# A change to a kernel

A Trainium2 kernel in raw Bass. Each change is traced through the code before it is run; then its result is given, and at the end why.

## The inputs

The reference program's inputs, by name, type and shape:

~~~text
x: float32 [32, 64, 128]
ctx_1024: float32 [32, 64, 128]
mask_1x1xSxS2_bk0: bool [1, 1, 64, 64]
L0_attn_W_Q: float32 [128, 128]
L0_attn_W_K: float32 [128, 128]
L0_attn_W_V: float32 [128, 128]
L0_attn_W_O: float32 [128, 128]
L0_xattn_Wq: float32 [128, 128]
L0_xattn_bq: float32 [128]
L0_xattn_Wk: float32 [128, 128]
L0_xattn_bk: float32 [128]
L0_xattn_Wv: float32 [128, 128]
L0_xattn_bv: float32 [128]
L0_xattn_Wo: float32 [128, 128]
L0_xattn_bo: float32 [128]
L0_ffn_W_in: float32 [2040, 128]
L0_ffn_b_in: float32 [2040]
L0_ffn_W_out: float32 [128, 2040]
~~~

## The kernel

This version passes the check below.

~~~python
from contextlib import ExitStack
import numpy as np
import concourse.bass as bass
from concourse import mybir
F32 = mybir.dt.float32
F32R = mybir.dt.float32r
BF16 = mybir.dt.bfloat16
U8 = mybir.dt.uint8
ACT = mybir.ActivationFunctionType
ALU = mybir.AluOpType
AX_X = mybir.AxisListType.X
P = 128
D = 128
H = 16
HD = D // H
S = 64
B = 32
QUADS = B // 4
GROUPS = 4
TREES = 8
NODES = 255
INNER = 127
UNITS = 2 * TREES
CHUNKS = 4
CT = B * S // CHUNKS
BY_DVE = (13, 15)
SPLIT = 3
EPS = 1e-5
NEG = -1e30
def build(nc, io):
    with ExitStack() as ctx:
        def sb(name, shape, dt=F32):
            return ctx.enter_context(nc.sbuf_tensor(name, shape, dt))
        def bank(name):
            return ctx.enter_context(nc.psum_tensor(name, [P, 512], F32))
        def sem(name):
            return ctx.enter_context(nc.semaphore(name))
        x = sb("x", [P, QUADS, 2, D])
        ident = sb("ident", [P, P])
        ident16 = sb("ident16", [P, P], BF16)
        twice16 = sb("twice16", [P, P], BF16)
        w_qk = sb("w_qk", [P, 2, 2 * D])
        w_v = sb("w_v", [P, 2, 2, D // 2])
        w_o = sb("w_o", [P, 2, D])
        b_qk = sb("b_qk", [P, 2 * D])
        b_v = sb("b_v", [P, D])
        b_o = sb("b_o", [P, D])
        rope_cos = sb("rope_cos", [P, 2, 2, 2 * D])
        rope_sin = sb("rope_sin", [P, 2, 2, 2 * D])
        causal = sb("causal", [P, S], BF16)
        bias_a = sb("bias_a", [P, H, S], BF16)
        bias_b = sb("bias_b", [P, H, S], BF16)
        mask32 = sb("mask32", [P, S // 4], mybir.dt.int32)
        w_in = sb("w_in", [P, TREES * NODES])
        w_out = sb("w_out", [P, UNITS, D])
        b_in = sb("b_in", [P, UNITS])
        ancestor = sb("ancestor", [P, NODES], BF16)
        wanted = sb("wanted", [P, 2])
        head_mask = sb("head_mask", [P, 4])
        half = sb("half", [P, 4])
        stats = sb("stats", [P, 4, 6])
        mean_var = sb("mean_var", [P, 4, 2])
        var_eps = sb("var_eps", [P, 4])
        rstd = sb("rstd", [P, 4])
        carrier = sb("carrier", [P, 1])
        prime = sb("prime", [P, 2])
        silu_first = sb("silu_first", [P, 1])
        warm = sb("warm", [P, 512], BF16)
        xn = sb("xn", [P, 2, 2, D])
        ctx_in = sb("ctx_in", [P, 2, 2, D])
        xT = sb("xT", [P, 2, 4 * D])
        qk = sb("qk", [P, 2, 2, 2 * D])
        rot_a = sb("rot_a", [P, 2, 2 * D])
        rot_b = sb("rot_b", [P, 2, 2 * D])
        qk_rot = sb("qk_rot", [P, 2, 2, 2 * D])
        kT = sb("kT", [P, 2, 4, 2, P])
        qT = sb("qT", [P, 2, 2, P])
        v_blk = sb("v_blk", [P, 2, 4, H // 2, 2, HD + 1])
        row_max = sb("row_max", [P, GROUPS, 8])
        shifted = sb("shifted", [P, GROUPS, 512])
        prob = sb("prob", [P, GROUPS, 512])
        inv_sum = sb("inv_sum", [P, 2 * H])
        o = sb("o", [P, 2, D])
        oT = sb("oT", [P, 2, P])
        xn_f = sb("xn_f", [P, 4, D])
        xf_h = sb("xf_h", [P, CHUNKS, CT], F32R)
        xf_l = sb("xf_l", [P, CHUNKS, CT], F32R)
        w_in_h = sb("w_in_h", [P, TREES * NODES], F32R)
        w_in_l = sb("w_in_l", [P, TREES * NODES], F32R)
        w_out_h = sb("w_out_h", [P, UNITS, D], F32R)
        w_out_l = sb("w_out_l", [P, UNITS, D], F32R)
        act_r = sb("act_r", [P, 8, CT])
        dec_r = sb("dec_r", [P, 4, CT], BF16)
        pick_r = sb("pick_r", [P, 4, CT])
        pick_h = sb("pick_h", [P, 4, CT], F32R)
        pick_l = sb("pick_l", [P, 4, CT], F32R)
        yT = sb("yT", [P, CT])
        score_bank = [bank(f"score{j}") for j in range(GROUPS)]
        turn_bank = [bank(f"turn{j}") for j in range(2)]
        misc_bank = bank("misc")
        pv_bank = bank("pv")
        x_in = [sem("x_in0"), sem("x_in1")]
        const_in = [sem(f"const_in{i}") for i in range(5)]
        ctx_got = [sem("ctx_got0"), sem("ctx_got1")]
        out_done = sem("out_done")
        stats_part = sem("stats_part")
        mean_done = sem("mean_done")
        eps_added = sem("eps_added")
        xn_done = sem("xn_done")
        bo_added = sem("bo_added")
        v_init = sem("v_init")
        mask_done = sem("mask_done")
        qk_got = sem("qk_got")
        v_got = sem("v_got")
        max_done = sem("max_done")
        shift_done = sem("shift_done")
        inv_done = sem("inv_done")
        o_done = sem("o_done")
        x_new = sem("x_new")
        pool_init = sem("pool_init")
        rstd_done = sem("rstd_done")
        rot_done = sem("rot_done")
        rope_done = sem("rope_done")
        first_rope = sem("first_rope")
        warm_init = sem("warm_init")
        xT_ready = sem("xT_ready")
        qk_ready = sem("qk_ready")
        v_ready = sem("v_ready")
        kq_ready = sem("kq_ready")
        score_ready = sem("score_ready")
        turn_ready = sem("turn_ready")
        pv_ready = sem("pv_ready")
        oT_ready = sem("oT_ready")
        proj_ready = sem("proj_ready")
        xT_got = sem("xT_got")
        kq_got = sem("kq_got")
        exp_done = sem("exp_done")
        oT_got = sem("oT_got")
        f_xT_ready = sem("f_xT_ready")
        f_xh_done = sem("f_xh_done")
        f_xl_done = sem("f_xl_done")
        w_high = sem("w_high")
        w_low = sem("w_low")
        logit_ready = sem("logit_ready")
        act_done = sem("act_done")
        dec_done = sem("dec_done")
        count_ready = sem("count_ready")
        picked = sem("picked")
        pick_high = sem("pick_high")
        pick_low = sem("pick_low")
        pick_low_dve = sem("pick_low_dve")
        y_ready = sem("y_ready")
        yT_got = sem("yT_got")
        y_turned = sem("y_turned")
        block = ctx.enter_context(nc.Block())
        def at_least(n, least):
            return not isinstance(n, int) or n >= least
        def unit(c, u):
            return c * UNITS + u
        def rows(u):
            return INNER if u % 2 == 0 else P
        @block.sync
        def _(sp):
            x_view = io["x"].rearrange("(n t p) d -> p n t d", p=P, t=2)
            ctx_view = io["ctx"].rearrange("(n t p) d -> n p t d", p=P, t=2)
            sp.dma_start(x[:, 0:2], x_view[:, 0:2]).then_inc(x_in[0], 16)
            sp.dma_start(ident[:, :], io["ident"]).then_inc(const_in[0], 16)
            sp.dma_start(w_qk[:, :, :], io["w_qk"]).then_inc(const_in[0], 16)
            for t in range(2):
                sp.dma_start(rope_cos[:, :, t, :], io["cos"]).then_inc(const_in[1], 16)
                sp.dma_start(rope_sin[:, :, t, :], io["sin"]).then_inc(const_in[1], 16)
            sp.dma_start(w_v[:, :, :, :], io["w_v"]).then_inc(const_in[2], 16)
            sp.dma_start(head_mask[:, :], io["head_mask"]).then_inc(const_in[2], 16)
            sp.dma_start(ident16[:, :], io["ident16"]).then_inc(const_in[2], 16)
            sp.dma_start(causal[:, :], io["causal"]).then_inc(const_in[2], 16)
            sp.dma_start(w_o[:, :, :], io["w_o"]).then_inc(const_in[2], 16)
            sp.dma_start(x[:, 2:QUADS], x_view[:, 2:QUADS]).then_inc(x_in[1], 16)
            sp.dma_start(mask32[S:P, :], io["mask"]).then_inc(const_in[3], 16)
            sp.dma_start(twice16[:, :], io["twice16"]).then_inc(const_in[3], 16)
            sp.dma_start(bias_a[:, :, :], io["bias_a"]).then_inc(const_in[3], 16)
            sp.dma_start(bias_b[0:S, :, :], io["bias_b"]).then_inc(const_in[3], 16)
            sp.dma_start(b_qk[:, :], io["b_qk"].partition_broadcast(P)).then_inc(const_in[3], 16)
            sp.dma_start(b_v[:, :], io["b_v"].partition_broadcast(P)).then_inc(const_in[3], 16)
            sp.dma_start(b_o[:, :], io["b_o"].partition_broadcast(P)).then_inc(const_in[3], 16)
            sp.dma_start(w_in[:, :], io["w_in"]).then_inc(const_in[4], 16)
            sp.dma_start(w_out[:, :, :], io["w_out"]).then_inc(const_in[4], 16)
            sp.dma_start(b_in[:, :], io["b_in"]).then_inc(const_in[4], 16)
            sp.dma_start(ancestor[0:INNER, :], io["ancestor"]).then_inc(const_in[4], 16)
            sp.dma_start(wanted[:, :], io["wanted"]).then_inc(const_in[4], 16)
            with sp.Fori(0, QUADS // 2) as half_q:
                for p in range(2):
                    q = half_q * 2 + p
                    sp.wait_ge(xT_ready, q + QUADS - 1)
                    sp.dma_start(ctx_in[:, p], ctx_view[q]).then_inc(ctx_got[p], 16)
            out_view = io["out"].rearrange("(c t p) d -> c p t d", p=P, t=4)
            xc = x[:, :, :, :].rearrange("p (c a) t d -> p c (a t) d", a=2)
            with sp.Fori(0, CHUNKS) as c:
                sp.wait_ge(x_new, c + 2 * QUADS + 2)
                sp.dma_start(out_view[c], xc[:, c]).then_inc(out_done, 16)
            sp.wait_ge(out_done, 16 * CHUNKS)
        @block.tensor
        def _(pe):
            mm = nc.tensor.matmul
            def turn_kq(n, p):
                if at_least(n, 1):
                    pe.wait_ge(rope_done, n + 1)
                else:
                    pe.wait_ge(first_rope, 1)
                pe.wait_ge(v_got, n + 1)
                for half_, c0 in enumerate((D, 0)):
                    for t in range(2):
                        c = (2 * half_ + t) * P
                        last = nc.tensor.transpose(misc_bank[:, c:c + P], qk_rot[:, p, t, c0:c0 + D], ident[:, :])
                last.then_inc(kq_ready, 1)
            def turn_x(n, p, cross, bank=misc_bank):
                pe.wait_ge(xn_done, n + 1)
                if at_least(n, 2):
                    pe.wait_ge(kq_got, n)
                for t in range(2):
                    last = nc.tensor.transpose(bank[:, t * P:(t + 1) * P], xn[:, p, t, :], ident[:, :])
                if cross:
                    pe.wait_ge(ctx_got[p], n * 8 - 8 * (QUADS + p) + 16)
                    for t in range(2):
                        last = nc.tensor.transpose(bank[:, (2 + t) * P:(3 + t) * P],
                                                   ctx_in[:, p, t, :], ident[:, :])
                last.then_inc(xT_ready, 1)
            def project_qk(n, p, cross, bank=misc_bank):
                pe.wait_ge(xT_got, n + 1)
                for t in range(2):
                    at = bank[:, t * 2 * D:(t + 1) * 2 * D]
                    if cross:
                        mm(at[:, 0:D], xT[:, p, t * P:(t + 1) * P], w_qk[:, 1, 0:D], start=True, stop=True)
                        last = mm(at[:, D:2 * D], xT[:, p, (2 + t) * P:(3 + t) * P], w_qk[:, 1, D:2 * D],
                                  start=True, stop=True)
                    else:
                        last = mm(at, xT[:, p, t * P:(t + 1) * P], w_qk[:, 0, :], start=True, stop=True)
                last.then_inc(qk_ready, 1)
            def project_v(n, p, cross, bank=misc_bank):
                pe.wait_ge(qk_got, n + 1)
                for b in range(4):
                    c = (2 * P if cross else 0) + b * S
                    for a in range(2):
                        last = mm(bank[S * a:S * a + S, b * S:(b + 1) * S], xT[:, p, c:c + S],
                                  w_v[:, int(cross), a, :], start=True, stop=True)
                last.then_inc(v_ready, 1)
            def biases(cross, groups):
                for j in groups:
                    out = score_bank[j]
                    if cross:
                        both = out[:, :].rearrange("p (t i k) -> p t i k", t=2, i=4)
                        for k, table in enumerate((bias_a, bias_b)):
                            bias = table[:, 4 * j:4 * j + 4, :].unsqueeze(1).to_broadcast([P, 2, 4, S])
                            mm(both, twice16[:, :], bias, start=(k == 0), stop=False, skip_group_check=True)
                    else:
                        mm(out[:, :].rearrange("p (a k) -> p a k", k=S), ident16[:, :],
                           causal[:, :].unsqueeze(1).to_broadcast([P, 8, S]), start=True, stop=False,
                           skip_group_check=True)
            def scores(n, p, groups):
                if groups[0] == 0:
                    pe.wait_ge(kq_got, n + 1)
                for t in range(2):
                    for j in groups:
                        r = slice(32 * j, 32 * j + 32)
                        for b in range(2):
                            last = mm(score_bank[j][S * b:S * b + S, t * 256:(t + 1) * 256],
                                      qT[r, p, t, S * b:S * b + S], kT[r, p, :, t, S * b:S * b + S],
                                      start=False, stop=True, skip_group_check=True)
                        if t == 1:
                            last.then_inc(score_ready, 1)
            def turn_scores(s, j):
                pe.wait_ge(shift_done, s * 4 + j + 1)
                if j >= 2:
                    pe.wait_ge(exp_done, s * 4 + j - 1)
                for c in range(4):
                    last = nc.tensor.transpose(turn_bank[j % 2][:, c * P:(c + 1) * P],
                                               shifted[:, j, c * P:(c + 1) * P], ident[:, :])
                last.then_inc(turn_ready, 1)
            def attend(s, p, j):
                pe.wait_ge(exp_done, s * 4 + j + 1)
                if j == 0:
                    pe.wait_ge(x_new, s + 1)
                for t in range(2):
                    for m in range(2):
                        pair = 2 * j + m
                        c = (t * 8 + pair) * 2 * (HD + 1)
                        for b in range(2):
                            q0 = (2 * t + m) * P + S * b
                            last = mm(pv_bank[S * b:S * b + S, c:c + 2 * (HD + 1)], prob[:, j, q0:q0 + S],
                                      v_blk[:, p, 2 * t + b, pair, :, :].rearrange("p a e -> p (a e)"), start=True, stop=True)
                if j == 3:
                    last.then_inc(pv_ready, 1)
            def turn_o(s):
                pe.wait_ge(o_done, s + 1)
                for t in range(2):
                    last = nc.tensor.transpose(pv_bank[:, t * P:(t + 1) * P], o[:, t, :], ident[:, :])
                last.then_inc(oT_ready, 1)
            def project_o(s, cross):
                pe.wait_ge(oT_got, s + 1)
                for t in range(2):
                    last = mm(pv_bank[:, t * D:(t + 1) * D], oT[:, t, :], w_o[:, int(cross), :],
                              start=True, stop=True)
                last.then_inc(proj_ready, 1)
            def step(s, p, c0, c1, c2):
                attends, scoring, projects = c0 is not None, c1 is not None, c2 is not None
                if attends:
                    turn_scores(s, 0)
                    turn_scores(s, 1)
                if scoring:
                    turn_kq(s + 1, 1 - p)
                if attends:
                    attend(s, p, 0)
                    for j in range(2, 4):
                        turn_scores(s, j)
                        attend(s, p, j - 1)
                if scoring:
                    biases(c1, (0,))
                if attends:
                    attend(s, p, 3)
                if projects:
                    turn_x(s + 2, p, c2)
                if scoring:
                    biases(c1, (1, 2) if c1 else (1, 2))
                if projects:
                    project_qk(s + 2, p, c2)
                if scoring:
                    scores(s + 1, 1 - p, (0, 1))
                if attends:
                    turn_o(s)
                if scoring:
                    biases(c1, (3,))
                if projects:
                    project_v(s + 2, p, c2)
                if attends:
                    project_o(s, c0)
                if scoring:
                    scores(s + 1, 1 - p, (2, 3))
            def f_turn_x(c):
                pe.wait_ge(xn_done, c + 2 * QUADS + 1)
                if isinstance(c, int):
                    pe.wait_ge(kq_got, 2 * QUADS)
                for t in range(4):
                    last = nc.tensor.transpose(misc_bank[:, t * P:(t + 1) * P], xn_f[:, t, :], ident[:, :])
                last.then_inc(f_xT_ready, 1)
            def logits(c, u):
                if u >= 2 or at_least(c, 1):
                    pe.wait_ge(act_done, unit(c, u - 1))
                r, n0 = rows(u), (u % UNITS // 2) * NODES + (u % 2) * INNER
                for k, (w, v) in enumerate(((w_in_h, xf_h), (w_in_h, xf_l), (w_in_l, xf_h))):
                    last = mm(score_bank[u % 2][0:r, :], w[:, n0:n0 + r], v[:, c + u // UNITS, :], start=(k == 0), stop=(k == 2))
                last.then_inc(logit_ready, 1)
            count_bank = [score_bank[2], score_bank[3], turn_bank[0], turn_bank[1]]
            def counts(c, u):
                pe.wait_ge(dec_done, c * TREES + u // 2 + 1)
                r, n0 = rows(u), (u % 2) * INNER
                mm(count_bank[u % 4][0:r, :], ancestor[0:INNER, n0:n0 + r], dec_r[0:INNER, (u // 2) % 4, :],
                   start=True, stop=True).then_inc(count_ready, 1)
            def out_product(c, u):
                if isinstance(c, int) and c == CHUNKS - 1 and u in BY_DVE:
                    pe.wait_ge(pick_low_dve, BY_DVE.index(u) + 1)
                elif isinstance(c, int) and c == CHUNKS - 1:
                    pe.wait_ge(pick_low, unit(c, u + 1) - sum(v < u for v in BY_DVE))
                else:
                    pe.wait_ge(pick_low, unit(c, u + 1))
                if u == 0 and isinstance(c, int) and c == 0:
                    pe.wait_ge(x_new, 2 * QUADS + 1)
                elif u == 0:
                    pe.wait_ge(yT_got, c)
                r = rows(u)
                parts = ((w_out_h, pick_h), (w_out_h, pick_l), (w_out_l, pick_h))
                for k, (w, v) in enumerate(parts):
                    last = mm(pv_bank[:, :], w[0:r, u, :], v[0:r, u % 4, :], start=(u == 0 and k == 0),
                              stop=(u == UNITS - 1 and k == 2))
                if u == UNITS - 1:
                    last.then_inc(y_ready, 1)
            def turn_y(c):
                pe.wait_ge(yT_got, c + 1)
                for t in range(4):
                    last = nc.tensor.transpose(misc_bank[:, t * P:(t + 1) * P], yT[:, t * P:(t + 1) * P], ident[:, :])
                last.then_inc(y_turned, 1)
            def beat(c, u, more):
                if u + 2 < UNITS or more:
                    counts(c, u + 2)
                if u == UNITS - 4 and more:
                    pe.wait_ge(f_xl_done, c + 2)
                if u + 4 < UNITS or more:
                    logits(c, u + 4)
                if u == 9 and more:
                    pe.wait_ge(x_new, c + 2 * QUADS + 1)
                    f_turn_x(c + 1)
                if u >= 1:
                    out_product(c, u - 1)
                elif at_least(c, 1):
                    out_product(c - 1, UNITS - 1)
            def first_beats(c):
                for u in range(SPLIT):
                    beat(c, u, True)
            def raise_clock(products):
                for k in range(products):
                    mm(pv_bank[:, :], warm[:, 0:P], warm[:, :], start=True, stop=True)
            pe.wait_ge(warm_init, 1)
            raise_clock(11)
            pe.wait_ge(const_in[0], 32)
            turn_x(0, 0, False)
            project_qk(0, 0, False)
            turn_x(1, 1, False, turn_bank[0])
            project_qk(1, 1, False, turn_bank[0])
            pe.wait_ge(const_in[2], 80)
            project_v(0, 0, False)
            biases(False, (0, 1))
            turn_kq(0, 0)
            project_v(1, 1, False, turn_bank[0])
            raise_clock(4)
            scores(0, 0, (0, 1))
            biases(False, (2, 3))
            raise_clock(2)
            scores(0, 0, (2, 3))
            pe.wait_ge(v_got, 2)
            with pe.Fori(0, QUADS // 2 - 1) as pair:
                for p in range(2):
                    step(pair * 2 + p, p, False, False, False)
            step(QUADS - 2, 0, False, False, True)
            pe.wait_ge(const_in[3], 112)
            pe.wait_ge(mask_done, 1)
            step(QUADS - 1, 1, False, True, True)
            with pe.Fori(QUADS // 2, QUADS - 1) as pair:
                for p in range(2):
                    step(pair * 2 + p, p, True, True, True)
            step(2 * QUADS - 2, 0, True, True, None)
            f_turn_x(0)
            last_q = 2 * QUADS - 1
            turn_scores(last_q, 0)
            turn_scores(last_q, 1)
            attend(last_q, 1, 0)
            turn_scores(last_q, 2)
            attend(last_q, 1, 1)
            turn_scores(last_q, 3)
            attend(last_q, 1, 2)
            pe.wait_ge(w_low, 2)
            pe.wait_ge(f_xl_done, 1)
            logits(0, 0)
            attend(last_q, 1, 3)
            logits(0, 1)
            pe.wait_ge(const_in[4], 80)
            counts(0, 0)
            counts(0, 1)
            turn_o(last_q)
            logits(0, 2)
            logits(0, 3)
            project_o(last_q, True)
            first_beats(0)
            with pe.Fori(0, CHUNKS - 1) as c:
                for u in range(SPLIT, UNITS):
                    beat(c, u, True)
                first_beats(c + 1)
                turn_y(c)
            for u in range(SPLIT, UNITS):
                beat(CHUNKS - 1, u, False)
            out_product(CHUNKS - 1, UNITS - 1)
            turn_y(CHUNKS - 1)
        @block.scalar
        def _(act):
            copy = nc.scalar.copy
            def exps(s, j):
                act.wait_ge(turn_ready, s * 4 + j + 1)
                nc.scalar.activation(prob[:, j, :], turn_bank[j % 2][:, :], ACT.Exp).then_inc(exp_done, 1)
            def get_k(p, i):
                nc.scalar.activation(kT[:, p, i].rearrange("p t k -> p (t k)"), misc_bank[:, 0:2 * P],
                                     ACT.Copy, scale=head_mask[:, i:i + 1])
            def get_q(p):
                copy(qT[:, p, :, :].rearrange("p t k -> p (t k)"), misc_bank[:, 2 * P:4 * P]).then_inc(kq_got, 1)
            def get_xT(n, p, cross, bank=misc_bank):
                act.wait_ge(xT_ready, n + 1)
                w = 4 * P if cross else 2 * P
                copy(xT[:, p, 0:w], bank[:, 0:w]).then_inc(xT_got, 1)
            def get_oT(s):
                act.wait_ge(oT_ready, s + 1)
                copy(oT[:, :, :].rearrange("p t k -> p (t k)"), pv_bank[:, 0:2 * P]).then_inc(oT_got, 1)
            def step(s, p, c0, c1, c2, spare=None):
                attends, scoring, projects = c0 is not None, c1 is not None, c2 is not None
                if attends:
                    exps(s, 0)
                    exps(s, 1)
                if scoring:
                    act.wait_ge(kq_ready, s + 2)
                    get_k(1 - p, 0)
                    get_k(1 - p, 1)
                if attends:
                    exps(s, 2)
                if scoring:
                    get_k(1 - p, 2)
                    get_k(1 - p, 3)
                if attends:
                    exps(s, 3)
                if scoring:
                    get_q(1 - p)
                if projects:
                    get_xT(s + 2, p, c2)
                if spare is not None:
                    spare()
                if attends:
                    get_oT(s)
            get_xT(0, 0, False)
            get_xT(1, 1, False, turn_bank[0])
            act.wait_ge(const_in[2], 80)
            act.wait_ge(kq_ready, 1)
            for i in range(GROUPS):
                get_k(0, i)
            get_q(0)
            with act.Fori(0, QUADS // 2 - 1) as pair:
                for p in range(2):
                    step(pair * 2 + p, p, False, False, False)
            act.wait_ge(const_in[4], 80)
            step(QUADS - 2, 0, False, False, True,
                 spare=lambda: copy(w_in_h[:, :], w_in[:, :]).then_inc(w_high, 1))
            step(QUADS - 1, 1, False, True, True,
                 spare=lambda: copy(w_out_h[:, :, :], w_out[:, :, :]).then_inc(w_high, 1))
            with act.Fori(QUADS // 2, QUADS - 1) as pair:
                for p in range(2):
                    step(pair * 2 + p, p, True, True, True)
            def f_x(c):
                act.wait_ge(f_xT_ready, c + 1)
                copy(xf_h[:, c, :], misc_bank[:, :]).then_inc(f_xh_done, 1)
            def silu(c, u):
                r, v = rows(u), u % UNITS
                act.wait_ge(logit_ready, unit(c, u + 1))
                if isinstance(c, int) and (c, u) == (0, 0):
                    act.wait_ge(dec_done, 1)
                nc.scalar.activation(act_r[0:r, u % 8, :], score_bank[u % 2][0:r, :], ACT.Silu,
                                     bias=b_in[0:r, v:v + 1]).then_inc(act_done, 1)
            def high(c, u):
                act.wait_ge(picked, unit(c, u + 1))
                copy(pick_h[0:rows(u), u % 4, :], pick_r[0:rows(u), u % 4, :]).then_inc(pick_high, 1)
            def beat(c, u, more):
                if u == 10 and more:
                    f_x(c + 1)
                if u + 4 < UNITS or more:
                    silu(c, u + 4)
                if u == 0 and at_least(c, 1):
                    get_y(c - 1)
                if u + 2 < UNITS or more:
                    high(c, u + 2)
            def get_y(c):
                act.wait_ge(y_ready, c + 1)
                copy(yT[:, :], pv_bank[:, :]).then_inc(yT_got, 1)
            step(2 * QUADS - 2, 0, True, True, None)
            f_x(0)
            for j in range(GROUPS):
                exps(2 * QUADS - 1, j)
            act.wait_ge(pool_init, 1)
            nc.scalar.activation(silu_first[:, :], half[:, 0:1], ACT.Silu)
            silu(0, 0)
            silu(0, 1)
            silu(0, 2)
            get_oT(2 * QUADS - 1)
            high(0, 0)
            silu(0, 3)
            high(0, 1)
            for u in range(SPLIT):
                beat(0, u, True)
            with act.Fori(0, CHUNKS - 1) as c:
                for u in range(SPLIT, UNITS):
                    beat(c, u, True)
                for u in range(SPLIT):
                    beat(c + 1, u, True)
            for u in range(SPLIT, UNITS):
                beat(CHUNKS - 1, u, False)
            get_y(CHUNKS - 1)
        @block.vector
        def _(dve):
            tt, ts = nc.vector.tensor_tensor, nc.vector.tensor_scalar
            def moments(n, tiles):
                tile_stats(tiles)
                all_stats(n, len(tiles))
            def tile_stats(tiles):
                for t, tile in enumerate(tiles):
                    last = nc.vector.bn_stats(stats[:, t, :], tile)
                last.then_inc(stats_part, 1)
            def all_stats(n, k):
                if at_least(n, 1):
                    dve.wait_ge(xn_done, n)
                dve.wait_ge(stats_part, n + 1)
                nc.vector.memset(carrier[:, :], 0.0)
                for t in range(k):
                    last = nc.vector.bn_aggr(mean_var[:, t, :], stats[:, t, :])
                last.then_inc(mean_done, 1)
                dve.wait_ge(mean_done, n + 1)
                ts(var_eps[:, 0:k], mean_var[:, 0:k, 1], EPS, None, ALU.add).then_inc(eps_added, 1)
            def norm(n, tiles, outs):
                dve.wait_ge(rstd_done, n + 1)
                scale(tiles, outs, range(len(tiles))).then_inc(xn_done, 1)
            def scale(tiles, outs, some):
                for t in some:
                    last = ts(outs[t], tiles[t], mean_var[:, t, 0:1], rstd[:, t:t + 1], ALU.subtract, ALU.mult)
                return last
            def norm_quad(n, p, cross):
                q = n - QUADS if cross else n
                tiles = [x[:, q, t, :] for t in range(2)]
                moments(n, tiles)
                if at_least(n, 2):
                    dve.wait_ge(xT_ready, n - 1)
                norm(n, tiles, [xn[:, p, t, :] for t in range(2)])
                if cross:
                    dve.wait_ge(xn_done, n + 1)
                    tt(x[:, q], x[:, q], b_o[:, :].unsqueeze(1).to_broadcast([P, 2, D]), ALU.add).then_inc(bo_added, 1)
            def get_qk(n, p, cross, bank=misc_bank):
                dve.wait_ge(qk_ready, n + 1)
                if at_least(n, 2):
                    dve.wait_ge(rope_done, n - 1)
                got = bank[:, :].rearrange("p (t c) -> p t c", t=2)
                if cross:
                    last = tt(qk[:, p], got, b_qk[:, :].unsqueeze(1).to_broadcast([P, 2, 2 * D]), ALU.add)
                else:
                    last = nc.vector.tensor_copy(qk[:, p], got)
                last.then_inc(qk_got, 1)
            def get_v(n, p, cross, bank=misc_bank):
                dve.wait_ge(v_ready, n + 1)
                got = bank[:, 0:4 * S].rearrange("p (b h e) -> p b h e", b=4, e=HD)
                bias = b_v[:, :].rearrange("p (h a e) -> p h a e", a=2, e=HD)
                for a in range(2):
                    r = slice(S * a, S * a + S)
                    to, src = v_blk[r, p, :, :, a, 0:HD], got[r]
                    if cross:
                        last = tt(to, src, bias[r, :, a, :].unsqueeze(1).to_broadcast([S, 4, H // 2, HD]), ALU.add)
                    else:
                        last = nc.vector.tensor_copy(to, src)
                last.then_inc(v_got, 1)
            def shift(n, j):
                dve.wait_ge(score_ready, n * 4 + j + 1)
                if at_least(n, 1):
                    dve.wait_ge(shift_done, n * 4 + j - 3)
                got = score_bank[j][:, :].rearrange("p (a k) -> p a k", k=S)
                nc.vector.reduce_max(row_max[:, j, :], got, AX_X).then_inc(max_done, 1)
                dve.wait_ge(max_done, n * 4 + j + 1)
                tt(shifted[:, j, :].rearrange("p (a k) -> p a k", k=S), got,
                   row_max[:, j, :].unsqueeze(2).to_broadcast([P, 8, S]), ALU.subtract).then_inc(shift_done, 1)
            def normalise(s):
                dve.wait_ge(pv_ready, s + 1)
                dve.wait_ge(x_new, s + 1)
                got = pv_bank[:, 0:2 * H * (HD + 1)].rearrange("p (a e) -> p a e", e=HD + 1)
                nc.vector.reciprocal(inv_sum[:, :].unsqueeze(2), got[:, :, HD:HD + 1]).then_inc(inv_done, 1)
                dve.wait_ge(inv_done, s + 1)
                tt(o[:, :, :].rearrange("p t (h e) -> p (t h) e", e=HD), got[:, :, 0:HD],
                   inv_sum[:, :].unsqueeze(2).to_broadcast([P, 2 * H, HD]), ALU.mult).then_inc(o_done, 1)
            def residual(s, cross):
                q = s - QUADS if cross else s
                dve.wait_ge(proj_ready, s + 1)
                if cross:
                    dve.wait_ge(bo_added, q + 1)
                at = x[:, q].rearrange("p t d -> p (t d)")
                tt(at, pv_bank[:, 0:2 * D], at, ALU.add).then_inc(x_new, 1)
            def rope_first():
                dve.wait_ge(const_in[1], 64)
                dve.wait_ge(qk_ready, 1)
                got = misc_bank[:, :]
                cos = rope_cos[:, 0].rearrange("p t c -> p (t c)")
                sin = rope_sin[:, 0].rearrange("p t c -> p (t c)")
                ra = rot_a[:, :, :].rearrange("p t c -> p (t c)")
                rb = rot_b[:, :, :].rearrange("p t c -> p (t c)")
                def pairs(v):
                    return v.rearrange("p (h a) -> p h a", a=2)
                tt(ra, got, cos, ALU.mult)
                tt(pairs(rb), pairs(got)[:, :, ::-1], pairs(sin), ALU.mult).then_inc(qk_got, 1)
                dve.wait_ge(qk_got, 1)
                tt(qk_rot[:, 0].rearrange("p t c -> p (t c)"), ra, rb, ALU.add).then_inc(first_rope, 1)
            def step(s, p, c0, c1, c2):
                attends, scoring, projects = c0 is not None, c1 is not None, c2 is not None
                if projects:
                    norm_quad(s + 2, p, c2)
                if attends:
                    normalise(s)
                if projects:
                    get_qk(s + 2, p, c2)
                if scoring:
                    shift(s + 1, 0)
                    shift(s + 1, 1)
                if projects:
                    get_v(s + 2, p, c2)
                if attends:
                    residual(s, c0)
                if scoring:
                    shift(s + 1, 2)
                    shift(s + 1, 3)
            nc.vector.memset(warm[:, :], 0.0).then_inc(warm_init, 1)
            nc.vector.memset(v_blk[:, :, :, :, :, :].rearrange("p a b h c e -> p (a b h c e)"), 0.0).then_inc(v_init, 1)
            nc.vector.memset(inv_sum[:, :], 1.0).then_inc(x_new, 1)
            dve.wait_ge(v_init, 1)
            for a in range(2):
                for p in range(2):
                    last = nc.vector.memset(v_blk[S * a:S * a + S, p, :, :, a, HD:HD + 1], 1.0)
            last.then_inc(v_init, 1)
            dve.wait_ge(v_init, 2)
            dve.wait_ge(x_in[0], 16)
            norm_quad(0, 0, False)
            norm_quad(1, 1, False)
            rope_first()
            get_v(0, 0, False)
            get_qk(1, 1, False, turn_bank[0])
            get_v(1, 1, False, turn_bank[0])
            for j in range(GROUPS):
                shift(0, j)
            dve.wait_ge(x_in[1], 16)
            dve.wait_ge(const_in[3], 112)
            ts(bias_b[S:P, :, :], mask32[S:P, :].bitcast(U8).unsqueeze(1).to_broadcast([S, H, S]), 1.0, -NEG,
               ALU.subtract, ALU.mult).then_inc(mask_done, 1)
            with dve.Fori(0, QUADS // 2 - 1) as pair:
                for p in range(2):
                    step(pair * 2 + p, p, False, False, False)
            step(QUADS - 2, 0, False, False, True)
            step(QUADS - 1, 1, False, True, True)
            with dve.Fori(QUADS // 2, QUADS - 1) as pair:
                for p in range(2):
                    step(pair * 2 + p, p, True, True, True)
            xc = x[:, :, :, :].rearrange("p (c a) t d -> p c (a t d)", a=2)
            def f_tiles(c):
                return [xc[:, c, t * D:(t + 1) * D] for t in range(4)]
            xn_f_tiles = [xn_f[:, t, :] for t in range(4)]
            def f_norm(c):
                norm(c + 2 * QUADS, f_tiles(c), xn_f_tiles)
            def f_x_low(c):
                dve.wait_ge(f_xh_done, c + 1)
                tt(xf_l[:, c, :], misc_bank[:, :], xf_h[:, c, :].bitcast(F32), ALU.subtract).then_inc(f_xl_done, 1)
            moments(2 * QUADS, f_tiles(0))
            normalise(2 * QUADS - 2)
            f_norm(0)
            for j in range(3):
                shift(2 * QUADS - 1, j)
            residual(2 * QUADS - 2, True)
            shift(2 * QUADS - 1, 3)
            f_x_low(0)
            def decide(c, u):
                if isinstance(c, int) and (c, u) == (0, 0):
                    dve.wait_ge(logit_ready, 1)
                else:
                    dve.wait_ge(act_done, unit(c, u + 1))
                v = u % UNITS
                ts(dec_r[0:INNER, (u // 2) % 4, :], score_bank[u % 2][0:INNER, :], b_in[0:INNER, v:v + 1], 0.0,
                   ALU.add, ALU.is_gt).then_inc(dec_done, 1)
            count_bank = [score_bank[2], score_bank[3], turn_bank[0], turn_bank[1]]
            def pick(c, u):
                r = rows(u)
                dve.wait_ge(act_done, unit(c, u + 1))
                dve.wait_ge(count_ready, unit(c, u + 1))
                nc.vector.scalar_tensor_tensor(
                    out=pick_r[0:r, u % 4, :], in0=count_bank[u % 4][0:r, :], scalar=wanted[0:r, u % 2:u % 2 + 1],
                    in1=act_r[0:r, u % 8, :], op0=ALU.is_equal, op1=ALU.mult).then_inc(picked, 1)
            def beat(c, u, more):
                if u + 2 < UNITS or more:
                    pick(c, u + 2)
                if u == 10 and more:
                    f_x_low(c + 1)
                if u % 2 == 0 and (u + 4 < UNITS or more):
                    decide(c, u + 4)
                if u == 3 and more:
                    tile_stats(f_tiles(c + 1))
                if u == 4 and more:
                    all_stats(c + 2 * QUADS + 1, 4)
                if u == 6 and more:
                    dve.wait_ge(rstd_done, c + 2 * QUADS + 2)
                    scale(f_tiles(c + 1), xn_f_tiles, (0, 1))
                if u == 7 and more:
                    scale(f_tiles(c + 1), xn_f_tiles, (2, 3)).then_inc(xn_done, 1)
            def low(u):
                dve.wait_ge(pick_high, unit(CHUNKS - 1, u + 1))
                tt(pick_l[:, u % 4, :], pick_r[:, u % 4, :], pick_h[:, u % 4, :].bitcast(F32),
                   ALU.subtract).then_inc(pick_low_dve, 1)
            def f_residual(c):
                dve.wait_ge(y_turned, c + 1)
                tt(xc[:, c, :], misc_bank[:, :], xc[:, c, :], ALU.add).then_inc(x_new, 1)
            dve.wait_ge(const_in[4], 80)
            decide(0, 0)
            normalise(2 * QUADS - 1)
            pick(0, 0)
            pick(0, 1)
            decide(0, 2)
            residual(2 * QUADS - 1, True)
            dve.wait_ge(x_new, 2 * QUADS + 1)
            for u in range(SPLIT):
                beat(0, u, True)
            with dve.Fori(0, CHUNKS - 1) as c:
                for u in range(SPLIT, UNITS):
                    beat(c, u, True)
                for u in range(SPLIT):
                    beat(c + 1, u, True)
                f_residual(c)
            for u in range(SPLIT, UNITS):
                beat(CHUNKS - 1, u, False)
                if u == UNITS - 4:
                    low(UNITS - 3)
                if u == UNITS - 3:
                    low(UNITS - 1)
            f_residual(CHUNKS - 1)
        @block.gpsimd
        def _(pool):
            tt, ts = nc.gpsimd.tensor_tensor, nc.gpsimd.tensor_scalar
            def invert(n, k):
                pool.wait_ge(eps_added, n + 1)
                tt(rstd[:, 0:k], var_eps[:, 0:k], half[:, 0:k], ALU.pow).then_inc(rstd_done, 1)
            def rope(n, p, cross):
                a = int(cross)
                pool.wait_ge(qk_got, n + 1)
                if at_least(n, 1):
                    pool.wait_ge(rope_done, n)
                if at_least(n, 2):
                    pool.wait_ge(kq_ready, n - 1)
                flat = qk[:, p].rearrange("p t c -> p (t c)")
                cos = rope_cos[:, a].rearrange("p t c -> p (t c)")
                sin = rope_sin[:, a].rearrange("p t c -> p (t c)")
                ra = rot_a[:, :, :].rearrange("p t c -> p (t c)")
                rb = rot_b[:, :, :].rearrange("p t c -> p (t c)")
                tt(ra, flat, cos, ALU.mult)
                if cross:
                    def pairs(v):
                        return v.rearrange("p (h a e) -> p h a e", a=2, e=HD // 2)
                    tt(pairs(rb), pairs(flat)[:, :, ::-1, :], pairs(sin), ALU.mult).then_inc(rot_done, 1)
                else:
                    def pairs(v):
                        return v.rearrange("p (h a) -> p h a", a=2)
                    tt(pairs(rb), pairs(flat)[:, :, ::-1], pairs(sin), ALU.mult).then_inc(rot_done, 1)
                pool.wait_ge(rot_done, n + 1)
                tt(qk_rot[:, p].rearrange("p t c -> p (t c)"), ra, rb, ALU.add).then_inc(rope_done, 1)
            def weight_low(k):
                w, h, lo = ((w_in[:, :], w_in_h[:, :], w_in_l[:, :]),
                            (w_out[:, :, :], w_out_h[:, :, :], w_out_l[:, :, :]))[k]
                pool.wait_ge(w_high, k + 1)
                tt(lo, w, h.bitcast(F32), ALU.subtract).then_inc(w_low, 1)
            nc.gpsimd.memset(half[:, :], -0.5).then_inc(pool_init, 1)
            nc.gpsimd.memset(prime[:, 0:1], 0.0).then_inc(rot_done, 1)
            nc.gpsimd.memset(prime[:, 1:2], 0.0).then_inc(rope_done, 1)
            pool.wait_ge(pool_init, 1)
            invert(0, 2)
            invert(1, 2)
            pool.wait_ge(const_in[1], 64)
            pool.wait_ge(first_rope, 1)
            rope(1, 1, False)
            with pool.Fori(1, QUADS // 2) as pair:
                for p in range(2):
                    invert(pair * 2 + p, 2)
                    rope(pair * 2 + p, p, False)
            for p in range(2):
                invert(QUADS + p, 2)
                rope(QUADS + p, p, True)
                weight_low(p)
            with pool.Fori(QUADS // 2 + 1, QUADS) as pair:
                for p in range(2):
                    invert(pair * 2 + p, 2)
                    rope(pair * 2 + p, p, True)
            invert(2 * QUADS, 4)
            def low(c, u):
                r = rows(u)
                pool.wait_ge(pick_high, unit(c, u + 1))
                tt(pick_l[0:r, u % 4, :], pick_r[0:r, u % 4, :], pick_h[0:r, u % 4, :].bitcast(F32),
                   ALU.subtract).then_inc(pick_low, 1)
            with pool.Fori(0, CHUNKS - 1) as c:
                for u in range(UNITS):
                    low(c, u)
                    if u == 5:
                        invert(c + 2 * QUADS + 1, 4)
            for u in range(UNITS):
                if u not in BY_DVE:
                    low(CHUNKS - 1, u)
def constants():
    bf = mybir.dt.np(BF16)
    f = np.float32
    k = np.arange(HD // 2, dtype=f)
    inv_self = (f(10000.0) ** (f(-2.0) * k / f(HD))).astype(f)
    inv_cross = (1.0 / 10000.0 ** (np.arange(0, HD, 2, dtype=f) / HD)).astype(f)
    pos = (np.arange(P) % S).astype(f)
    cos, sin = np.zeros((2, P, 2, 2, H, HD), f)
    ang = pos[:, None] * inv_self
    cos[:, 0] = np.repeat(np.cos(ang), 2, -1)[:, None, None]
    sin[:, 0] = np.stack([-np.sin(ang), np.sin(ang)], -1).reshape(P, HD)[:, None, None]
    ang = pos[:, None] * inv_cross
    cos[:, 1] = np.concatenate([np.cos(ang), np.cos(ang)], -1)[:, None, None]
    sin[:, 1] = np.concatenate([-np.sin(ang), np.sin(ang)], -1)[:, None, None]
    scale = f(HD ** -0.5)
    cos[:, :, 0] *= scale
    sin[:, :, 0] *= scale
    i = np.arange(S)
    causal = np.where(i[None, :] <= i[:, None], 0.0, NEG)
    slopes = (2.0 ** (-2.0 ** (-(np.log2(H) - 3)) * np.arange(1, H + 1, dtype=f))).astype(f)
    dist = -np.abs(i[:, None] - i[None, :]).astype(f)
    alibi = slopes[None, :, None] * dist[:, None, :]
    hi = alibi.astype(bf)
    mid = (alibi - hi.astype(f)).astype(bf)
    lo = (alibi - hi.astype(f) - mid.astype(f)).astype(bf)
    anc = np.zeros((INNER, NODES), f)
    wanted = np.zeros((P, 2), f)
    for node in range(NODES):
        at, ones = node, 0
        while at > 0:
            up, side = (at - 1) // 2, (at - 1) % 2
            anc[up, node] = -1.0 if side else 1.0
            ones += side
            at = up
        wanted[node if node < INNER else node - INNER, int(node >= INNER)] = -ones
    eye = np.eye(S)
    return {
        "head_mask": (np.arange(P)[:, None] // HD % 4 == np.arange(4)).astype(f),
        "ident": np.eye(P, dtype=f), "ident16": np.eye(P).astype(bf), "twice16": np.block([[eye, eye], [eye, eye]]).astype(bf),
        "cos": cos.reshape(P, 2, 2 * D), "sin": sin.reshape(P, 2, 2 * D),
        "causal": np.concatenate([causal, causal]).astype(bf),
        "bias_a": np.concatenate([hi, mid]), "bias_b": lo,
        "ancestor": anc.astype(bf), "wanted": wanted,
    }
def kernel(**inputs):
    import concourse.bacc as bacc
    from concourse.bass_utils import run_bass_kernel_spmd
    a = {k: np.asarray(v) for k, v in inputs.items()}
    b_in = a["L0_ffn_b_in"].reshape(TREES, NODES)
    unit_bias = np.zeros((P, TREES, 2), b_in.dtype)
    unit_bias[0:INNER, :, 0] = b_in[:, 0:INNER].T
    unit_bias[:, :, 1] = b_in[:, INNER:].T
    w_out = a["L0_ffn_W_out"].T.reshape(TREES, NODES, D)
    unit_out = np.zeros((P, TREES, 2, D), w_out.dtype)
    unit_out[0:INNER, :, 0] = w_out[:, 0:INNER].transpose(1, 0, 2)
    unit_out[:, :, 1] = w_out[:, INNER:].transpose(1, 0, 2)
    arrays = {
        "x": a["x"].reshape(B * S, D),
        "ctx": a["ctx_1024"].reshape(B * S, D),
        "mask": a["mask_1x1xSxS2_bk0"].reshape(S, S).view(np.int32),
        "w_qk": np.stack([np.concatenate([a["L0_attn_W_Q"].T, a["L0_attn_W_K"].T], 1),
                          np.concatenate([a["L0_xattn_Wq"].T, a["L0_xattn_Wk"].T], 1)], 1),
        "w_v": np.stack([a[k].T.reshape(D, H // 2, 2, HD).transpose(0, 2, 1, 3).reshape(D, 2, D // 2)
                         for k in ("L0_attn_W_V", "L0_xattn_Wv")], 1),
        "w_o": np.stack([a["L0_attn_W_O"].T, a["L0_xattn_Wo"].T], 1),
        "b_qk": np.concatenate([a["L0_xattn_bq"], a["L0_xattn_bk"]]),
        "b_v": a["L0_xattn_bv"],
        "b_o": a["L0_xattn_bo"],
        "w_in": a["L0_ffn_W_in"].T,
        "w_out": unit_out.reshape(P, UNITS, D),
        "b_in": unit_bias.reshape(P, UNITS),
        **constants(),
    }
    arrays = {k: np.ascontiguousarray(v) for k, v in arrays.items()}
    nc = bacc.Bacc("TRN2", target_bir_lowering=False, num_devices=1)
    io = {k: nc.dram_tensor(f"in_{k}", v.shape, mybir.dt.from_np(v.dtype), kind="ExternalInput").ap()
          for k, v in arrays.items()}
    io["out"] = nc.dram_tensor("out_x", (B * S, D), F32, kind="ExternalOutput").ap()
    build(nc, io)
    r = run_bass_kernel_spmd(nc, [{f"in_{k}": v for k, v in arrays.items()}], core_ids=[0])
    return r.results[0]["out_x"].reshape(B, S, D)
~~~

## The check

Each version is built for the chip and then run in the instruction-level simulator with its race detector on. The run must end, and the outputs must be finite and agree with the reference within bounds. A version can fail by a data race, a semaphore race, a deadlock, NaN or inf, wrong values, a read of memory that it has not written, or a refusal by the build. The simulator fills memory that was never written with NaN and refuses most reads of bytes that still belong to an earlier tile.

## Change 1, to the kernel above

~~~diff
--- before.py
+++ after.py
@@ -23,7 +23,7 @@
 UNITS = 2 * TREES
 CHUNKS = 4
 CT = B * S // CHUNKS
-BY_DVE = (13, 15)
+BY_DVE = (13, 14, 15)
 SPLIT = 3
 EPS = 1e-5
 NEG = -1e30
@@ -787,6 +787,7 @@
                 if u == UNITS - 4:
                     low(UNITS - 3)
                 if u == UNITS - 3:
+                    low(UNITS - 2)
                     low(UNITS - 1)
             f_residual(CHUNKS - 1)
         @block.gpsimd
~~~

### Trace

1. The hunks, in order.
- Hunk 1: `BY_DVE` becomes `(13, 14, 15)`. It is read in `out_product` (waits on `pick_low_dve` and `pick_low`) and in Pool's last loop (`if u not in BY_DVE`).
- Hunk 2: VectorE gains `low(UNITS - 2)`, that is `low(14)`, in the last chunk after `beat(3, 13, False)` and before `low(15)`. It touches `pick_l`, `pick_r` and `pick_h` slot 14 % 4 = 2, `pick_high` and `pick_low_dve`.

2. Do the counts still meet? Pool makes 3 × 16 = 48 increments of `pick_low` in its loop, then u = 0..12 in the last chunk, giving 61. PE's `out_product(3, 12)` waits for `unit(3, 13) - 0` = 61, which Pool reaches. For u = 13, 14, 15, `BY_DVE.index(u) + 1` gives 1, 2, 3 on `pick_low_dve`. VectorE issues `low(13)` at u = 12, then `low(14)` and `low(15)` at u = 13, so there are three increments in that order. Earlier chunks hold a symbolic c or c = 0 and take the plain `pick_low` branch. The counts agree.

3. Can `low(14)` wait for ever? It waits for `pick_high` ≥ `unit(3, 15)` = 63. That is ScalarE's `high(3, 14)`, issued in its beat 12, which waits for `picked` ≥ 63. `pick(3, 14)` is issued in VectorE's beat 12, ahead of `low(14)`. That pick needs `count_ready` 63, from PE's `counts(3, 14)` in beat 12, which comes before `out_product(3, 11)` there and needs no low of 14. `low(15)` likewise needs `pick(3, 15)` from VectorE's beat 13, which has already been issued. No cycle is found.

4. Is overwriting `pick_l` slot 2 ordered after its last reader? The reader is PE's `out_product(3, 10)`, issued in beat 11. `counts(3, 14)` follows it in beat 12, and the Trainium skill's TensorE page states that matmuls complete in program order. So `count_ready` 63, then `picked` 63, then `pick_high` 63 place the write after that read. Pool's older write of the slot, `low(3, 10)`, was awaited by PE through `pick_low` before `out_product(3, 10)`. The ordering closes.

5. Are the operands legal? All three are SBUF, start at partition 0 and cover 512 fp32 columns, in the form already used by `low(13)`. The `.bitcast(F32)` of an F32R tensor keeps the size. No quadrant mismatch arises.

6. Who writes the bytes that `low(14)` reads? The VectorE helper is `tt(pick_l[:, u % 4, :], pick_r[:, u % 4, :], pick_h[:, u % 4, :].bitcast(F32), ALU.subtract)`: all 128 partitions, unlike Pool's helper, which slices `[0:r]`.
- For u = 13 and 15, `rows(u)` is 128, and slots 1 and 3 are filled on all partitions.
- For u = 14, `rows(14)` is `INNER` = 127. `pick` writes `pick_r[0:r, u % 4, :]`, so partitions 0..126. `high` writes `pick_h[0:rows(u), u % 4, :]`, the same range.

7. Could an earlier unit have filled partition 127 of slot 2? Slot 2 is used by u = 2, 6, 10, 14 in every chunk. All are even, so each trip from chunk 0 to chunk 3 writes 127 rows. There is no memset of `pick_r` or `pick_h`; VectorE's memsets are of `warm`, `v_blk`, `inv_sum` and `carrier`, and Pool's of `half` and `prime`. Both are separate `sb(...)` tensors. So `pick_r[127, 2, 0:512]` and `pick_h[127, 2, 0:512]` have no writer at all when `low(14)` reads them.

8. Would the fault spread to the output? `out_product(3, 14)` reads `v[0:r, u % 4, :]` with r = 127, so partition 127 of `pick_l` never enters a matmul. The output would remain finite and right; the subtraction still reads 2 × 512 never-written words, which the simulator holds as NaN.

9. Weighing: semaphores, slot reuse and legality close. The one fault is certain on every schedule: the full-partition read in `low(14)` of a row that even units never write. The forecast is a failure at that instruction as a read of unwritten memory; a report of NaN on the way is the nearest alternative name for the same event.

Verdict before the run: it reads memory that it has not written, or goes out of bounds (chance of passing: 4 in 100).

### Result

The version read memory that it had not written, or went out of bounds.

~~~text
RuntimeError: Attempt to read data for sbuf tensor pick_r (id: 62) accessed memory that's partially uninitialized
~~~

## Trying a fix

Steps 6 and 7 found it: the message's `pick_r` is the first input of the full-partition `low(14)`, partly unwritten because `rows(14)` is 127. VectorE's `low` must slice all three operands by `rows(u)`, `pick_h` included, as Pool's does; units 13 and 15 keep 128.

~~~diff
--- before.py
+++ after.py
@@ -762,5 +762,6 @@
             def low(u):
                 dve.wait_ge(pick_high, unit(CHUNKS - 1, u + 1))
-                tt(pick_l[:, u % 4, :], pick_r[:, u % 4, :], pick_h[:, u % 4, :].bitcast(F32),
+                r = rows(u)
+                tt(pick_l[0:r, u % 4, :], pick_r[0:r, u % 4, :], pick_h[0:r, u % 4, :].bitcast(F32),
                    ALU.subtract).then_inc(pick_low_dve, 1)
             def f_residual(c):
~~~

For unit 14 the three operands now cover the 127 partitions that `pick` and `high` write and `out_product` reads, so no unwritten row is touched. The waits and the three increments of `pick_low_dve` are unchanged. The remaining risk is a race on slot 2 or on that semaphore hidden by the early stop; the chain from `out_product(3, 10)` through `counts(3, 14)`, `picked` and `pick_high` makes that unlikely. Chance of passing: 95 in 100.

The patched version passed the check.

The passing run confirms that slicing all three operands by `rows(u)` closes the read and that units 13, 14 and 15 can stay on VectorE; the patched version was not run on a chip. The patch cures the fault, adds no wait and gives up nothing of the change. Clearing slot 2 of `pick_r` and `pick_h` beforehand would be another place to mend, untested and needing its own ordering.

## Why change 1 failed

The deciding rule, that a version can fail by a read of memory that it has not written, comes from the check. The full-partition lines also stand in the passing kernel. There `BY_DVE` held only 13 and 15, both odd, with `rows` = 128, which protected them.

On a chip the stray row would land only in `pick_l[127, 2, :]`. `out_product` reads `v[0:r, u % 4, :]` with r = 127, and VectorE lanes do not mix partitions, so by the code the output is unharmed; only the checker objects. A chip run: not run.

The trace in hindsight. Steps 6 and 7 decided it, and both hold: the failing run stopped at the read that they forecast.

The recounts hold: 48 + 13 = 61 increments of `pick_low`, three of `pick_low_dve`, and 63 for `picked` and `pick_high`; `out_product(3, 10)` is issued in beat 11, before `counts(3, 14)` in beat 12.

The failing run does not settle all of steps 2 to 4; the patched version, which keeps the count of three and the order of the calls, passed the check.

To carry over. When a work item moves to another engine's copy of a helper, compare the partition slices of the two helpers for that item's row count, and check that each partition read in its buffer slot has a writer.
